# A change to a kernel

A Trainium2 kernel in raw Bass. Each change is traced through the code before it is run; then its result is given, and at the end why.

## The inputs

The reference program's inputs, by name, type and shape:

~~~text
x: float32 [6250, 64]
src: int32 [206250]
dst: int32 [206250]
edge_attr_16: float32 [206250, 16]
edge_attr_32: float32 [206250, 32]
L0_gnn_W1: float32 [80, 64]
L0_gnn_b1: float32 [64]
L0_gnn_Wres: float32 [64, 64]
L0_gnn_bres: float32 [64]
L1_gnn_Wq0: float32 [64, 64]
L1_gnn_bq0: float32 [64]
L1_gnn_Wk0: float32 [64, 64]
L1_gnn_bk0: float32 [64]
L1_gnn_Wv0: float32 [64, 64]
L1_gnn_bv0: float32 [64]
L1_gnn_We0: float32 [32, 64]
L1_gnn_Ws0: float32 [64, 64]
L1_gnn_bs0: float32 [64]
L1_gnn_Wq1: float32 [64, 64]
L1_gnn_bq1: float32 [64]
L1_gnn_Wk1: float32 [64, 64]
L1_gnn_bk1: float32 [64]
L1_gnn_Wv1: float32 [64, 64]
L1_gnn_bv1: float32 [64]
L1_gnn_We1: float32 [32, 64]
L1_gnn_Ws1: float32 [64, 64]
L1_gnn_bs1: float32 [64]
L1_gnn_Wq2: float32 [64, 64]
L1_gnn_bq2: float32 [64]
L1_gnn_Wk2: float32 [64, 64]
L1_gnn_bk2: float32 [64]
L1_gnn_Wv2: float32 [64, 64]
L1_gnn_bv2: float32 [64]
L1_gnn_We2: float32 [32, 64]
L1_gnn_Ws2: float32 [64, 64]
L1_gnn_bs2: float32 [64]
L1_gnn_prelu_a: float32 []
~~~

## The kernel

This version passes the check below. Parts that the changes do not touch are left out, as marked.

~~~python
import numpy as np
from contextlib import ExitStack
import concourse.bass as bass
# ... lines 4 to 9 stand in the diff
AX = mybir.AxisListType
BIG = 2.0 ** 99
EPS = 1e-5
T = 8
BE = 128 * T
BIAS = 6
W = 64
SL = 4
class Sizes:
    def __init__(self, n, e):
        self.n = n
        self.e = e
        self.blocks = -(-e // BE)
        self.blocks += self.blocks % 2
        self.tiles = -(-(n + 1 + W) // 128)
        self.nc = self.tiles * 128
        self.idle = n + 1
        self.peel = (self.blocks - 3) % 3
        self.smax = W + self.blocks + -(-(n + 1) // W) + 3 + 3
        assert self.idle + W <= self.nc and self.smax <= 512
class At:
# ... lines 31 to 37 left out
    def slot(self):
        return self.c % 3
    def times(self, k, add):
        return self.i * k + (self.c // 3 * k + add)
    def value(self):
        return self.i * 3 + self.c
# ... lines 44 to 47 left out
def build(nc, z, a, ctx):
    B, NCOL, NT, SM = z.blocks, z.nc, z.tiles, z.smax
    N = z.n
    def sb(name, shape, dt=F32):
        return ctx.enter_context(nc.sbuf_tensor(name, shape, dt))
    def pb(name, shape, dt=F32):
        return ctx.enter_context(nc.psum_tensor(name, shape, dt))
# ... lines 55 to 59 left out
    acc = sb("acc", [66, NCOL])
# ... lines 61 to 64 left out
    bd16 = sb("bd16", [128, T * 64])
    wkvq = sb("wkvq", [65, 3, 192])
    bd32 = sb("bd32", [128, 3, 256])
    wskip = sb("wskip", [65, 3, 64])
    pra = sb("pra", [128, 1])
    dn = sb("dn", [128, 2, 4, 2])
    ident = sb("ident", [128, 128])
    cmat = sb("cmat", [128, W])
    cmb = sb("cmb", [128, W], BF16)
    idb = sb("idb", [128, 128], BF16)
    e0 = sb("e0", [64, 1])
    f0 = sb("f0", [128, 1])
# ... lines 77 to 82 stand in the diff
    flf = sb("flf", [1, 2, B])
    wi = sb("wi", [1, 2, B], I32)
    pe_ = sb("pe_", [1, 4, B + 1])
    pcol = sb("pcol", [128, 2, 2])
    cmp_ = sb("cmp_", [128, 2, SM])
    dlh = sb("dlh", [128, 2, 128])
    ones = sb("ones", [128, 128])
    n3 = sb("n3", [1, 2, SM])
    stg = sb("stg", [128, SL, 4, 192])
    stq = sb("stq", [128, SL, 4, 192], BF16)
    rq = sb("rq", [128, SL, 4, 64])
    G = [sb(f"G{u}", [128, T, 128]) for u in range(3)]
    sdn = [sb(f"sdn{u}", [128, 3 * T], I32) for u in range(3)]
    ea = [sb(f"ea{u}", [128, 256]) for u in range(3)]
# ... lines 97 to 103 stand in the diff
    vals = [sb(f"vals{u}", [128, T, 66]) for u in range(3)]
    al = [sb(f"al{u}", [128, 2 * T]) for u in range(3)]
    tb = [sb(f"tb{u}", [16, 128]) for u in range(3)]
    flg = [sb(f"flg{u}", [16, 128]) for u in range(3)]
    Fs = sb("Fs", [16, 128])
    fw = [sb(f"fw{u}", [128, T, 8], BF16) for u in range(3)]
    cont = [sb(f"cont{u}", [128, 1]) for u in range(3)]
    cr = sb("cr", [128, 8], BF16)
    fm = sb("fm", [128, T, 2])
    onb = sb("onb", [1, W], BF16)
    cb = sb("cb", [1, 2, 4 * (T + 1)], BF16)
    lm = [sb(f"lm{u}", [128, T]) for u in range(3)]
    X = sb("X", [W, 2, T + 1])
    Mm = sb("Mm", [W, 2])
    Mb = sb("Mb", [W, 8], BF16)
    d1 = sb("d1", [128, T, 2])
    df = sb("df", [W, 2])
# ... lines 121 to 127 stand in the diff
    pG = pb("pG", [128, 512])
    pAT = pS[0:16, 0:128]
    pFb = pS[:, 128:144]
    pMn = pY[0:W, 0:4 * (T + 1)]
    pMe = pS[:, 256:256 + 6 * T]
    pFac = pG[0:66, 64:65]
# ... lines 134 to 138 left out
    def place(names):
        return {n: k + 1 for k, n in enumerate(names)}
    def row(v, m):
# ... lines 142 to 144 left out
    s_fl = sem("firsts_landed")
    s_o = sem("out_landed")
    su_V, su_P, su_G = sem("setup_V"), sem("setup_P"), sem("setup_G")
    NWL = 4 + T + 3 * (6 + 4 + 2) + 1
    W_ALL = 16 * NWL
    HB = B // 2
# ... lines 151 to 159 stand in the diff
        e.wait_ge(su_V, pSV["bd32"])
        e.dma_start(w1[0:64, :], a["W1"][0:64, :]).then_inc(s_w, 16)
        e.dma_start(w1[64:65, :], row(a["b1"], 1)).then_inc(s_w, 16)
        e.dma_start(wr[0:64, :], a["Wres"]).then_inc(s_w, 16)
        e.dma_start(wr[64:65, :], row(a["bres"], 1)).then_inc(s_w, 16)
        for j in range(T):
            e.dma_start(bd16[16 * j:16 * j + 16, 64 * j:64 * j + 64], a["W1"][64:80, :]).then_inc(s_w, 16)
        for l in range(3):
            for m, c in enumerate("kvq"):
                e.dma_start(wkvq[0:64, l, 64 * m:64 * m + 64], a[f"W{c}{l}"]).then_inc(s_w, 16)
                e.dma_start(wkvq[64:65, l, 64 * m:64 * m + 64], row(a[f"b{c}{l}"], 1)).then_inc(s_w, 16)
            for j in range(4):
                e.dma_start(bd32[32 * j:32 * j + 32, l, 64 * j:64 * j + 64], a[f"We{l}"]).then_inc(s_w, 16)
            e.dma_start(wskip[0:64, l, :], a[f"Ws{l}"]).then_inc(s_w, 16)
            e.dma_start(wskip[64:65, l, :], row(a[f"bs{l}"], 1)).then_inc(s_w, 16)
        e.dma_start(pra[:, :], a["prelu"].rearrange("(a m) -> a m", a=1).to_broadcast([128, 1])).then_inc(s_w, 16)
# ... lines 176 to 178 left out
    def pool_setup(e):
        e.memset(ident[:, :], 0.0).then_inc(su_G, 1)
        e.memset(cmat[:, :], 0.0).then_inc(su_G, 1)
        e.memset(e0[:, :], 0.0).then_inc(su_G, 1)
        e.memset(ones[:, :], 1.0).then_inc(su_G, 1)
        e.wait_ge(su_G, pSG["ones"])
        e.affine_select(out=ident[:, :], in_=ident[:, :], compare_op=ALU.not_equal, fill=1.0,
                        base=0, pattern=[[-1, 128]], channel_multiplier=1).then_inc(su_G, 1)
        e.affine_select(out=cmat[:, :], in_=cmat[:, :], compare_op=ALU.not_equal, fill=1.0,
# ... lines 188 to 193 stand in the diff
        e.wait_ge(su_G, pSG["hone"])
        e.memset(acc[:, :], 0.0).then_inc(su_G, 1)
    def vector_setup(e):
        e.memset(bd16[:, :], 0.0).then_inc(su_V, 1)
        e.memset(bd32[:, :, :], 0.0).then_inc(su_V, 1)
        e.wait_ge(su_G, pSG["iota"])
        e.tensor_copy(cmb[:, :], cmat[:, :]).then_inc(su_V, 1)
        e.tensor_copy(idb[:, :], ident[:, :]).then_inc(su_V, 1)
# ... lines 202 to 205 left out
        e.wait_ge(su_V, pSV["span"])
        e.tensor_scalar(wi[:, 1, :], wi[:, 0, :], 6, None, ALU.arith_shift_right).then_inc(su_V, 1)
        e.wait_ge(su_V, pSV["shift"])
        e.memset(pe_[:, :, :], 0.0).then_inc(su_V, 1)
        e.wait_ge(su_V, pSV["zero"])
        e.memset(pe_[:, 3, :], 1.0).then_inc(su_V, 1)
        e.wait_ge(su_V, pSV["one"])
        e.tensor_copy(pe_[:, 0, 0:B], wi[:, 1, :]).then_inc(su_V, 1)
        e.wait_ge(su_V, pSV["windows"])
        e.tensor_scalar(pe_[:, 0, 0:B], pe_[:, 0, 0:B], 1.0, None, ALU.add).then_inc(su_V, 1)
        e.wait_ge(su_V, pSV["windows1"])
        e.tensor_tensor_scan(pe_[:, 1, 1:B + 1], pe_[:, 3, 0:B], pe_[:, 0, 0:B], 0.0,
                             ALU.mult, ALU.add).then_inc(su_V, 1)
        e.wait_ge(su_V, pSV["scan"])
        e.scalar_tensor_tensor(pe_[:, 2, 0:B], pe_[:, 1, 0:B], -float(W), flf[:, 0, :],
                               ALU.mult, ALU.add).then_inc(su_V, 1)
        e.wait_ge(su_V, pSV["delta"])
        e.tensor_tensor(pe_[:, 0, 0:B - 1], pe_[:, 2, 1:B], pe_[:, 2, 0:B - 1], ALU.subtract).then_inc(su_V, 1)
        e.wait_ge(su_V, pSV["step"])
        e.memset(pe_[:, 0, B - 1:B], 0.0).then_inc(su_V, 1)
# ... lines 226 to 228 left out
        e.wait_ge(su_V, pSV["pcol"])
        for k in range(2):
            e.tensor_scalar(cmp_[0:HB, k, :], iof[0:HB, :], pcol[0:HB, 0, k:k + 1], None,
                            ALU.is_ge).then_inc(su_V, 1)
            e.tensor_scalar(dlh[0:HB, k, :], ones[0:HB, :], pcol[0:HB, 1, k:k + 1], None,
                            ALU.mult).then_inc(su_V, 1)
        e.wait_ge(su_P, pSP["g1"])
        e.wait_ge(su_V, pSV["f0"])
        e.scalar_tensor_tensor(bf[:, :], iof[:, :], float(W), pG[:, 0:SM], ALU.mult, ALU.add).then_inc(su_V, 1)
        e.wait_ge(su_V, pSV["base"])
        e.tensor_scalar(bf[:, :], bf[:, :], f0[:, 0:1], idle, ALU.add, ALU.min).then_inc(su_V, 1)
        e.tensor_scalar(cmp_[:, 0, :], pS[:, 0:SM], float(B), idle, ALU.is_ge, ALU.mult).then_inc(su_V, 1)
        e.wait_ge(su_V, pSV["over"])
        e.tensor_tensor(bf[:, :], bf[:, :], cmp_[:, 0, :], ALU.max).then_inc(su_V, 1)
        e.wait_ge(su_V, pSV["base2"])
        e.tensor_copy(tbl[:, 1, :], bf[:, :]).then_inc(su_V, 1)
        e.tensor_scalar(tbl[:, 0, :], pS[:, 0:SM], float(B - 1), None, ALU.min).then_inc(su_V, 1)
        e.tensor_scalar(n3[:, 0, :], iof[0:1, :], 3.0, 4.0 + z.peel, ALU.mult, ALU.add).then_inc(su_V, 1)
        e.wait_ge(su_V, pSV["n0"])
        e.tensor_scalar(n3[:, 0, :], n3[:, 0, :], pe_[:, 1, B:B + 1], None, ALU.is_le).then_inc(su_V, 1)
        e.wait_ge(su_V, pSV["n1"])
        e.tensor_reduce(n3[:, 1, 0:1], n3[:, 0, :], AX.X, ALU.add).then_inc(su_V, 1)
        e.wait_ge(su_V, pSV["n2"])
        e.tensor_copy(ntr[0:1, :], n3[:, 1, 0:1]).then_inc(su_V, 1)
        e.memset(pMe, 0.0).then_inc(su_V, 1)
        e.memset(onb[:, :], 1.0).then_inc(su_V, 1)
        e.memset(cb[:, :, :], 0.0).then_inc(su_V, 1)
        e.wait_ge(su_V, pSV["cb"])
# ... lines 257 to 262 stand in the diff
    def tensor_setup(e):
        e.wait_ge(su_V, pSV["step0"])
        e.wait_ge(su_G, pSG["iota"])
        for k in range(2):
            e.matmul(pQ[0:HB, k:k + 1], pe_[:, 1, 1 + k:B + 1:2], ones[0:1, 0:1],
                     start=True, stop=True).then_inc(su_P, 1)
            e.matmul(pQ[0:HB, 2 + k:3 + k], pe_[:, 0, k:B:2], ones[0:1, 0:1],
                     start=True, stop=True).then_inc(su_P, 1)
        e.matmul(pQ[:, 4:5], ones[0:1, :], flf[:, 0, 0:1], start=True, stop=True).then_inc(su_P, 1)
        e.wait_ge(su_V, pSV["dlh1"])
        for k in range(2):
            e.matmul(pS[:, 0:SM], ones[0:HB, :], cmp_[0:HB, k, :],
                     start=k == 0, stop=k == 1).then_inc(su_P, 1)
        for k in range(2):
            e.matmul(pG[:, 0:SM], dlh[0:HB, k, :], cmp_[0:HB, k, :],
# ... lines 278 to 284 left out
    def node_phase(name, kind, l, H, weights, lhs_n, kv, qt):
# ... lines 286 to 289 left out
        rows = 64 + H
        func = ACT.Relu if norm else ACT.Copy
        per = (1 if kv is None else 2) * 16
# ... lines 293 to 331 left out
        pV, pP, pA, pG_ = place(oV), place(oP), place(oA), place(oG)
# ... lines 333 to 353 left out
        def fold_P(e, c):
            u = c % 2
            ra, rb = (pS, pG)[u], (pQ, pY)[u]
            lhs = wr[:, :] if kind == "mean" else wskip[:, l, :]
            if c >= 2:
                e.wait_ge(own["V"], pV["val", c - 2])
            for j in range(tiles_of[c]):
                cols = slice(512 * c + 128 * j, 512 * c + 128 * j + 128)
                e.transpose(ra[:, rows * j:rows * j + rows], acc[0:rows, cols],
                            ident[0:rows, 0:rows]).then_inc(own["P"], 1)
            for j in range(tiles_of[c]):
                cols = slice(512 * c + 128 * j, 512 * c + 128 * j + 128)
                e.matmul(rb[:, 64 * j:64 * j + 64], hT[:, cols], lhs, start=True, stop=True).then_inc(own["P"], 1)
        def columns_P(e, c):
# ... lines 368 to 371 left out
            if c:
                e.wait_ge(own["A"], pA["col", c - 1])
            for j in range(tiles_of[c]):
                e.transpose(pE[2][0:64, 128 * j:128 * j + 128], WK[:, 4 * c + j, :],
                            ident[:, :]).then_inc(own["P"], 1)
        def rows_P(e, c):
            e.wait_ge(own["A"], pA["col", c])
            for h in range(0, tiles_of[c], 2):
                if c:
                    e.wait_ge(own["A"], pA["ev", c - 1, h])
# ... lines 382 to 401 left out
        def columns_A(e, c):
            e.wait_ge(own["P"], end_P("tr", c))
            e.activation(hT[0:64, 512 * c:512 * c + 128 * tiles_of[c]],
                         pE[2][0:64, 0:128 * tiles_of[c]], func).then_inc(own["A"], 1)
        def rows_A(e, c):
# ... lines 407 to 411 left out
            for h in range(0, tiles_of[c], 2):
                m = min(2, tiles_of[c] - h)
                e.wait_ge(own["P"], pP["mm", c, h + m - 1])
                e.activation(stg[:, g, h:h + m, 0:lhs_n],
                             pE[h // 2][:, 0:lhs_n * m].rearrange("p (t c) -> p t c", t=m),
                             ACT.Copy).then_inc(own["A"], 1)
            e.wait_ge(own["A"], pA["hi", c] - 1)
            e.activation(stq[:, g, 0:tiles_of[c], 0:64], stg[:, g, 0:tiles_of[c], lhs_n - 64:lhs_n],
                         ACT.Copy).then_inc(own["A"], 1)
        def sync(e):
            for c in range(NG):
                g = c % SL
                cover = slice(512 * c, 512 * c + 128 * tiles_of[c])
                if kv is not None:
                    e.wait_ge(own["A"], pA["hi", c] - 1)
# ... lines 427 to 431 left out
        def pool(e):
            for c in range(NG):
                e.wait_ge(own["P"], end_P("ftr", c))
                e.memset(acc[:, 512 * c:512 * c + 128 * tiles_of[c]], 0.0).then_inc(own["G"], 1)
# ... lines 436 to 446 left out
        def fold_V_ops(e, c):
# ... lines 448 to 454 left out
            e.tensor_scalar(den, pr[:, :, 64:64 + H], 1.0 if kind == "mean" else 1e-16, None,
                            ALU.max if kind == "mean" else ALU.add).then_inc(own["V"], 1)
# ... lines 457 to 459 left out
            e.tensor_tensor(
                tmp.rearrange("p t (h c) -> p t h c", h=H), pr[:, :, 0:64].rearrange("p t (h c) -> p t h c", h=H),
                den.unsqueeze(3).to_broadcast([128, m, H, 64 // H]), ALU.mult).then_inc(own["V"], 1)
            e.wait_ge(own["V"], pV["avg", c])
            e.tensor_tensor(val, tmp, skip, ALU.add).then_inc(own["V"], 1)
            e.wait_ge(own["V"], pV["val", c])
            if kind == "mean":
                e.scalar_tensor_tensor(xr, val, 0.0, xr, ALU.max, ALU.add).then_inc(own["V"], 1)
            elif kind == "last":
                e.tensor_tensor(xr, xr, val, ALU.add).then_inc(own["V"], 1)
            else:
                e.tensor_scalar(tmp, val, 0.0, pra[:, 0:1], ALU.min, ALU.mult).then_inc(own["V"], 1)
                e.wait_ge(own["V"], pV["neg", c])
                e.scalar_tensor_tensor(val, val, 0.0, tmp, ALU.max, ALU.add).then_inc(own["V"], 1)
        def norm_V_ops(e, n, fo):
            ts = slice(4 * fo[0], min(4 * fo[-1] + 4, NT))
            wide = [st[:, k, ts].unsqueeze(2).to_broadcast([128, ts.stop - ts.start, 64]) for k in range(4)]
            if folds:
                e.wait_ge(own["V"], pV[end_V, fo[-1]])
            e.tensor_reduce(st[:, 0, ts], XR[:, ts, :], AX.X, ALU.add).then_inc(own["V"], 1)
            e.wait_ge(own["V"], pV["sum", n])
            e.tensor_scalar(st[:, 0, ts], st[:, 0, ts], 1.0 / 64, None, ALU.mult).then_inc(own["V"], 1)
            e.wait_ge(own["V"], pV["mean", n])
            e.tensor_tensor(WK[:, ts, :], XR[:, ts, :], wide[0], ALU.subtract).then_inc(own["V"], 1)
            e.wait_ge(own["V"], pV["cen", n])
            e.tensor_tensor(SQ[:, ts, :], WK[:, ts, :], WK[:, ts, :], ALU.mult).then_inc(own["V"], 1)
            e.wait_ge(own["V"], pV["sq", n])
            e.tensor_reduce(st[:, 1, ts], SQ[:, ts, :], AX.X, ALU.add).then_inc(own["V"], 1)
            e.wait_ge(own["V"], pV["ssq", n])
            e.tensor_scalar(st[:, 1, ts], st[:, 1, ts], 1.0 / 64, EPS, ALU.mult, ALU.add).then_inc(own["V"], 1)
            e.wait_ge(own["A"], pA["std", n])
            e.reciprocal(st[:, 3, ts], st[:, 2, ts]).then_inc(own["V"], 1)
            e.wait_ge(own["V"], pV["rstd", n])
            e.tensor_tensor(WK[:, ts, :], WK[:, ts, :], wide[3], ALU.mult).then_inc(own["V"], 1)
        def rows_V(e, c):
# ... lines 495 to 498 left out
            e.wait_ge(own["A"], pA["hi", c])
            e.tensor_tensor(rr, src, hi, ALU.subtract).then_inc(own["V"], 1)
            e.wait_ge(own["V"], pV["rr", c])
            e.tensor_copy(mi, rr).then_inc(own["V"], 1)
            e.wait_ge(own["V"], pV["mi", c])
            e.tensor_tensor(lo, rr, mi, ALU.subtract).then_inc(own["V"], 1)
        done = {k: (own[k], len(o)) for k, o in zip("VPAG", (oV, oP, oA, oG))}
        part_end = [pV[end_V, c1 - 1] if folds else 0 for c0, c1 in parts]
        return dict(V=vector, P=tensor, A=scalar, G=pool, S=sync, done=done, tables=list(zip(s_t, stored)),
                    parts=[(own["V"], v) for v in part_end])
    spare = sem("spare")
    def edge_pass(name, kind, l, heads, qtab, kvtab, eat):
        H, C = heads, 64 // heads
        scale = 1.0 / float(np.sqrt(np.float32(C)))
        att = kind == "att"
        AR = 64 + H
        if att:
# ... lines 516 to 535 stand in the diff
        s_i = [sem(f"{name}_i{u}") for u in range(3)]
        s_e = [sem(f"{name}_e{u}") for u in range(3)]
        s_l = [sem(f"{name}_l{u}") for u in range(3)]
        s_g = [sem(f"{name}_g{u}") for u in range(3)]
# ... lines 540 to 546 stand in the diff
        def after(e, k, o, s):
            e.wait_ge(prog[k], val(k, o, s))
        def hold(e):
            e.sem_inc(spare, 1)
        def ge16(e, sems, per, s):
            e.wait_ge(sems[s.slot], s.times(16 * per, 16 * per))
        def v_O(e, s):
            u = s.slot
            ge16(e, s_i, 1, s)
            after(e, "P", "agg7", s - 3)
            return e.scalar_tensor_tensor(
# ... lines 558 to 563 stand in the diff
            return e.tensor_tensor(lm[u][:, :], sdn[u][:, T:2 * T], sdn[u][:, 2 * T:3 * T], ALU.not_equal)
        def v_cont(e, s):
            u, before = s.slot, (s - 1).slot
            if isinstance(s.i, int) and s.i == 0 and s.c == 0:
                return e.memset(cont[u][:, :], 0.0)
            ge16(e, s_i, 1, s - 1)
            return e.tensor_scalar(cont[u][:, :], sdn[before][:, 2 * T - 1:2 * T],
                                   bf[:, bass.ds(s.value(), 1)], None, ALU.is_equal)
# ... lines 572 to 578 stand in the diff
        def v_vj(e, s):
            u = s.slot
            return e.tensor_tensor(vj[u][:, :, :], G[u][:, :, 64:128],
                                   pE[u][:, :].rearrange("p (j c) -> p j c", c=64), ALU.add)
        def v_prod(e, s):
            after(e, "V", "kj", s)
            after(e, "P", "q15", s)
            return e.tensor_tensor(kj[:, :, :], kj[:, :, :], pQ[:, :].rearrange("p (j c) -> p j c", c=64), ALU.mult)
        def v_alpha(e, s):
            u = s.slot
            after(e, "V", "prod", s)
            return e.tensor_reduce(al[u][:, 0:H * T].rearrange("p (h j) -> p j h", h=H),
                                   kj[:, :, :].rearrange("p j (h c) -> p j h c", h=H), AX.X, ALU.add)
        def v_flag(e, s):
            u = s.slot
            after(e, "A", "tb", s)
            return e.tensor_tensor(flg[u][0:H * T, 1:128], tb[u][0:H * T, 0:127], tb[u][0:H * T, 1:128],
                                   ALU.subtract)
        def v_scan(e, s):
            u = s.slot
            after(e, "V", "flag", s)
            after(e, "P", "aT", s)
            return e.tensor_tensor_scan(Fs[0:H * T, :], flg[u][0:H * T, :], pAT[0:H * T, :], -BIG, ALU.add, ALU.max)
        def masked(e, s, out):
            return e.tensor_tensor(out, pFb[:, 0:H * T].rearrange("p (h j) -> p j h", h=H),
                                   lm[s.slot][:, :].unsqueeze(2).to_broadcast([128, T, H]), ALU.mult)
        def v_fhi(e, s):
            after(e, "P", "Fb", s)
            after(e, "V", "last", s)
            after(e, "P", f"Mn{T}", s - 3)
            return masked(e, s, fw[s.slot][:, :, 0:H])
        def v_fm(e, s):
            return masked(e, s, fm[:, :, 0:H])
        def v_flo(e, s):
            u = s.slot
# ... lines 614 to 617 left out
        def v_cr(e, s):
            u = s.slot
            after(e, "V", "cont", s)
            return e.tensor_scalar(cr[:, 0:3 * H], pme[:, T - 1, :], cont[u][:, 0:1], None, ALU.mult)
        def v_X(e, s):
            after(e, "P", f"Mn{T}", s)
            return e.tensor_reduce(X[:, 0:H, :], pmn.rearrange("p j (k h) -> p h j k", h=H), AX.X, ALU.add)
# ... lines 625 to 632 left out
        def v_df(e, s):
            after(e, "A", "fbw", s - 1)
            return e.tensor_tensor(df[:, 0:H], X[:, 0:H, T], Mm[:, 0:H], ALU.subtract)
        def v_d1(e, s):
            u = s.slot
            after(e, "P", f"Me{T - 1}", s)
# ... lines 639 to 643 left out
        def v_vals(e, s):
            u = s.slot
            after(e, "A", "w", s)
            after(e, "V", "vj", s)
            return e.tensor_tensor(
                vals[u][:, :, 0:64].rearrange("p j (h c) -> p j h c", h=H),
                vj[u][:, :, :].rearrange("p j (h c) -> p j h c", h=H),
                vals[u][:, :, 64:64 + H].unsqueeze(3).to_broadcast([128, T, H, C]), ALU.mult)
        base_of = {}
        def v_facc(e, s):
            base_of[s.c] = e.value_load(tbl[0:1, 1, bass.ds(s.value(), 1)], min_val=0, max_val=z.idle)
            after(e, "P", "agg7", s)
            after(e, "V", "acc", s - 1)
            c = acc[0:AR, bass.ds(base_of[s.c], 1)]
            return e.tensor_scalar(c, c, pFac[0:AR, :], None, ALU.mult)
        def v_acc(e, s):
            if att:
                after(e, "V", "facc", s)
            else:
                base_of[s.c] = e.value_load(tbl[0:1, 1, bass.ds(s.value(), 1)], min_val=0, max_val=z.idle)
                after(e, "V", "acc", s - 1)
# ... lines 665 to 697 stand in the diff
            after(e, "V", "alpha", s)
            hold(e)
            return e.transpose(pAT[0:H * T, :], al[u][:, 0:H * T], ident[:, :])
        def p_Fb(e, s):
            after(e, "V", "scan", s)
            hold(e)
            return e.transpose(pFb[:, 0:H * T], Fs[0:H * T, :], ident[0:H * T, 0:H * T])
        def p_Mc(e, s):
            after(e, "V", "X", s - 1)
            return e.matmul(pMn[:, 0:(T + 1) * 2 * H], onb[0:1, :], cb[0:1, H - 1, 0:(T + 1) * 2 * H],
                            start=True, stop=False)
        def p_Mf(e, s, j):
            u = s.slot
# ... lines 711 to 717 stand in the diff
            u = s.slot
# ... lines 719 to 725 stand in the diff
            u = s.slot
            if j == 0:
                after(e, "V", "Mlo", s)
                hold(e)
            return e.matmul(pme[:, j, :], OTs[u][0:W, j, :], Mb[:, 0:3 * H],
                            start=True, stop=True)
        def p_agg(e, s, j):
            u = s.slot
            if j == 0:
                if att:
                    after(e, "V", "vals", s)
                else:
                    after(e, "A", "relu", s)
                after(e, "V", "acc", s - 1)
            return e.matmul(pG[0:AR, 0:64], vals[u][:, j, 0:AR], O[u][:, j, :], start=j == 0, stop=j == T - 1)
        def p_fac(e, s):
            after(e, "A", "fbw", s)
            after(e, "V", "acc", s - 1)
            return e.matmul(pFac[0:AR, :], fb[:, 0:AR], e0[:, :], start=True, stop=True)
        def a_tb(e, s):
            u = s.slot
            ge16(e, s_l, NL, s)
            after(e, "V", "flag", s - 3)
            return e.activation(tb[u][0:H * T, :], dr[u][0:H * T, :], ACT.Identity, scale=BIG)
        def a_lb(e, s):
            u = s.slot
            after(e, "V", "last", s)
            after(e, "P", f"Mn{T}", s - 3)
            return e.activation(fw[u][:, :, 2 * H:3 * H], lm[u][:, :].unsqueeze(2).to_broadcast([128, T, H]),
                                ACT.Copy, scale=BIG)
# ... lines 756 to 768 stand in the diff
            return e.activation(
                fb[:, 0:64].rearrange("p (h c) -> p h c", h=H),
                df[:, 0:H].unsqueeze(2).to_broadcast([W, H, C]), ACT.Exp, scale=scale)
        def a_fbw(e, s):
            return e.activation(fb[:, 64:64 + H], df[:, 0:H], ACT.Exp, scale=scale)
        def a_w(e, s):
            u = s.slot
# ... lines 776 to 778 left out
        def a_relu(e, s):
            u = s.slot
            after(e, "P", "q15", s)
            after(e, "P", "agg7", s - 3)
            return e.activation(vals[u][:, :, 0:64], pE[u][:, :].rearrange("p (j c) -> p j c", c=64), ACT.Relu)
        def missing(e, k, t, first, last):
            t4 = t + BIAS
            n, m = pos[k][first], pos[k][last] + 1
            e.wait_ge(prog[k], t4.times(3 * K[k], 0) + t4.c % 3 * K[k] + n)
            e.sem_inc(prog[k], m - n)
        def vector_step(e, t, on):
            pV = prog["V"]
            zt, at, bt, ct = t + 2, t + 1, t, t - 1
# ... lines 792 to 799 stand in the diff
                    missing(e, "V", t, "acc", "acc")
                return
            if "Z" in on:
                v_cont(e, zt).then_inc(pV, 1)
                v_last(e, zt).then_inc(pV, 1)
            else:
                missing(e, "V", t, "cont", "last")
            if "B" in on:
# ... lines 808 to 811 left out
            else:
                missing(e, "V", t, "fhi", "cr")
            if "A" in on:
                v_kj(e, at).then_inc(pV, 1)
            else:
                missing(e, "V", t, "kj", "kj")
            if "B" in on:
# ... lines 819 to 823 left out
            else:
                missing(e, "V", t, "X", "df")
            if "A" in on:
                v_vj(e, at).then_inc(pV, 1)
            else:
                missing(e, "V", t, "vj", "vj")
            if "B" in on:
                v_d1(e, bt).then_inc(pV, 1)
                v_d(e, bt).then_inc(pV, 1)
            else:
                missing(e, "V", t, "d1", "d")
            if "B" in on:
                v_vals(e, bt).then_inc(pV, 1)
            else:
                missing(e, "V", t, "vals", "vals")
            if "A" in on:
                v_prod(e, at).then_inc(pV, 1)
                v_alpha(e, at).then_inc(pV, 1)
                v_flag(e, at).then_inc(pV, 1)
            else:
                missing(e, "V", t, "prod", "flag")
            if "C" in on:
                v_facc(e, ct).then_inc(pV, 1)
                v_acc(e, ct).then_inc(pV, 1)
            else:
                missing(e, "V", t, "facc", "acc")
            if "A" in on:
                v_scan(e, at).then_inc(pV, 1)
            else:
# ... lines 853 to 868 stand in the diff
                else:
                    missing(e, "P", t, "agg0", f"agg{T - 1}")
                if "A" in on:
                    for j in range(2 * T):
# ... lines 873 to 883 stand in the diff
                p_Mc(e, bt).then_inc(pP, 1)
                for j in range(T):
                    p_Mf(e, bt, j).then_inc(pP, 1)
                for j in range(T):
                    p_Mn(e, bt, j).then_inc(pP, 1)
                p_Mf(e, bt, T).then_inc(pP, 1)
# ... lines 890 to 900 stand in the diff
            else:
                missing(e, "P", t, "Me0", f"Me{T - 1}")
            if "C" in on:
                p_fac(e, ct).then_inc(pP, 1)
                for j in range(4):
                    p_agg(e, ct, j).then_inc(pP, 1)
            else:
                missing(e, "P", t, "fac", "agg3")
            if "A" in on:
                for j in range(2 * T):
                    p_q(e, at, j).then_inc(pP, 1)
            else:
                missing(e, "P", t, "q0", f"q{2 * T - 1}")
            if "C" in on:
                for j in range(4, T):
                    p_agg(e, ct, j).then_inc(pP, 1)
# ... lines 917 to 955 stand in the diff
                a_fbw(e, bt).then_inc(pA, 1)
            else:
                missing(e, "A", t, "w", "fbw")
            if "Z" in on:
                a_lb(e, zt).then_inc(pA, 1)
                a_Ob(e, zt).then_inc(pA, 1)
            else:
                missing(e, "A", t, "lb", "Ob")
        def count_of(e):
            return e.value_load(ntr[0:1, 0:1], min_val=1, max_val=(SM - 3 - z.peel) // 3)
        def val_end(k, n):
            return n * (3 * K[k]) + (BIAS + 4 + z.peel) * K[k]
        def vector(e, begin):
            for s, v in begin:
                e.wait_ge(s, v)
            e.sem_inc(prog["V"], (BIAS - 2) * K["V"])
            n = count_of(e)
            vector_step(e, At(0, -2), "Z")
# ... lines 974 to 982 left out
            vector_step(e, At(n, 3 + z.peel), "C")
            e.wait_ge(prog["V"], val_end("V", n))
            hold(e)
        def tensor(e, begin):
            for s, v in begin:
                e.wait_ge(s, v)
            e.sem_inc(prog["P"], (BIAS - 2) * K["P"])
            n = count_of(e)
            tensor_step(e, At(0, -2), "Z")
# ... lines 992 to 1000 left out
            tensor_step(e, At(n, 3 + z.peel), "C")
            e.wait_ge(prog["P"], val_end("P", n))
            hold(e)
        def scalar(e, begin):
            for s, v in begin:
                e.wait_ge(s, v)
            e.sem_inc(prog["A"], (BIAS - 2) * K["A"])
            n = count_of(e)
            scalar_step(e, At(0, -2), "Z")
# ... lines 1010 to 1018 left out
            scalar_step(e, At(n, 3 + z.peel), "C")
            e.wait_ge(prog["A"], val_end("A", n))
            hold(e)
        def block_of(e, s):
            return e.value_load(tbl[0:1, 0, bass.ds(s.value(), 1)], min_val=0, max_val=B - 1)
        def load_ids(e, s, b=None):
            u = s.slot
            b = block_of(e, s) if b is None else b
            if att:
                after(e, "V", "cont", s - 2)
                if not (isinstance(s.i, int) and s.c < 3):
                    hold(e)
                    ge16(e, s_g, T, s - 3)
            else:
                after(e, "V", "O", s - 3)
                hold(e)
# ... lines 1035 to 1041 stand in the diff
        def load_rest(e, s, b):
            u = s.slot
            if att:
                load_ea(e, s, b)
            base = e.value_load(tbl[0:1, 1, bass.ds(s.value(), 1)], min_val=0, max_val=z.idle)
# ... lines 1047 to 1052 stand in the diff
                    e.dma_start(dr[u][T * h:T * h + T, :],
                                a["dr"][bass.ds(b, 1)].rearrange("a p c -> (a p) c")).then_inc(s_l[u], 16)
        def every(e, begin, ready, f, do):
            for s, v in begin:
                e.wait_ge(s, v)
            n = count_of(e)
            first = [block_of(e, At(0, c)) for c in range(3)]
            for c in range(3):
                f(e, At(0, c), first[c])
# ... lines 1062 to 1070 left out
        def sync(e, begin, ready):
            def do(s, b, ids):
                if ids and att:
                    load_ids(e, s, b)
                load_rest(e, s, b)
            every(e, begin, ready, load_ids if att else lambda *x: None, do)
# ... lines 1077 to 1082 left out
        def gathers(e, s):
            u = s.slot
            ge16(e, s_i, 1, s)
            hold(e)
            after(e, "V", "vj", s - 3)
            hold(e)
            for j in range(T):
                e.indirect_dma_start(G[u][:, j, :], None, kvtab,
                                     bass.IndirectOffsetOnAxis(ap=sdn[u][:, j:j + 1], axis=0)).then_inc(s_g[u], 16)
# ... lines 1092 to 1100 left out
        return dict(V=vector, P=tensor, A=scalar, S=sync, G=pool if att else pool_ids)
# ... lines 1102 to 1105 left out
    for l in range(3):
        H = 2 if l < 2 else 1
# ... lines 1108 to 1112 left out
    before = [mean_end, att_end[0], att_end[1]]
# ... lines 1114 to 1156 left out
    def _(e):
        vector_setup(e)
        e.wait_ge(su_V, len(pSV))
        first["V"](e, [(s_x, 16)])
        mean_pass["V"](e, [(su_G, pSG["acc"]), first["done"]["V"]])
# ... lines 1162 to 1169 left out
    def _(e):
        tensor_setup(e)
        first["P"](e, [(su_G, pSG["hone"]), (s_w, W_ALL)])
        mean_pass["P"](e, [(s_w, W_ALL), first["done"]["V"], first["done"]["A"], (su_V, len(pSV))])
# ... lines 1174 to 1177 left out
def layout(x, src, dst, edge_attr_16, edge_attr_32, z):
    ep = z.blocks * BE
    out = {}
    xp = np.zeros((z.nc, 64), np.float32)
    xp[:z.n] = x
    out["x"] = xp
    s = np.zeros(ep, np.int32)
    s[:z.e] = src
    d = np.full(ep, z.n, np.int32)
    d[:z.e] = dst
    s3 = s.reshape(z.blocks, T, 128)
    d3 = d.reshape(z.blocks, T, 128)
    nx = np.full((z.blocks, T, 128), -1, np.int32)
# ... lines 1191 to 1196 stand in the diff
    e16 = np.zeros((ep, 16), np.float32)
    e16[:z.e] = edge_attr_16
    out["ea16"] = np.ascontiguousarray(e16.reshape(z.blocks, T, 128, 16).transpose(0, 1, 3, 2)).reshape(
        z.blocks, T * 16, 128)
    e32 = np.zeros((ep, 32), np.float32)
    e32[:z.e] = edge_attr_32
    out["ea32"] = np.ascontiguousarray(e32.reshape(z.blocks, 2, 4, 128, 32).transpose(0, 2, 4, 1, 3)).reshape(
        z.blocks, 128, 256)
    return out
def arrays_of(inputs, z):
    out = layout(*(np.asarray(inputs[k]) for k in ("x", "src", "dst", "edge_attr_16", "edge_attr_32")), z)
    for k in ("W1", "b1", "Wres", "bres"):
        out[k] = np.asarray(inputs["L0_gnn_" + k])
    for l in range(3):
        for k in ("Wq", "bq", "Wk", "bk", "Wv", "bv", "We", "Ws", "bs"):
            out[f"{k}{l}"] = np.asarray(inputs[f"L1_gnn_{k}{l}"])
    out["prelu"] = np.asarray(inputs["L1_gnn_prelu_a"]).reshape(1)
# ... lines 1214 to 1226 left out
~~~

## The check

Each version is built for the chip and then run in the instruction-level simulator with its race detector on. The run must end, and the outputs must be finite and agree with the reference within bounds. A version can fail by a data race, a semaphore race, a deadlock, NaN or inf, wrong values, a read of memory that it has not written, or a refusal by the build. The simulator fills memory that was never written with NaN and refuses most reads of bytes that still belong to an earlier tile.

## Change 1, to the kernel above

~~~diff
--- before.py
+++ after.py
@@ -4,6 +4,7 @@
 from concourse import mybir
 F32 = mybir.dt.float32
 I32 = mybir.dt.int32
+I16 = mybir.dt.int16
 BF16 = mybir.dt.bfloat16
 ALU = mybir.AluOpType
 ACT = mybir.ActivationFunctionType
@@ -77,6 +78,9 @@
     ioi = sb("ioi", [128, SM], I32)
     iof = sb("iof", [128, SM])
     bf = sb("bf", [128, SM])
+    pmi = sb("pmi", [128, 1], I32)
+    pmf = sb("pmf", [128, 1])
+    bfp = sb("bfp", [128, SM])
     tbl = sb("tbl", [128, 2, SM], I32)
     ntr = sb("ntr", [128, 1], I32)
     fl = sb("fl", [1, 2, B], I32)
@@ -97,7 +101,8 @@
     dr = [sb(f"dr{u}", [16, 128], I32) for u in range(3)]
     qw = [sb(f"qw{u}", [128, 128], BF16) for u in range(3)]
     O = [sb(f"O{u}", [128, T, W]) for u in range(3)]
-    Ob = [sb(f"Ob{u}", [128, T, 2, W], BF16) for u in range(3)]
+    Ob = [sb(f"Ob{u}", [128, T, W], BF16) for u in range(3)]
+    db = [sb(f"db{u}", [128, T * 128], I16) for u in range(3)]
     OTs = [sb(f"OTs{u}", [128, T, 128], BF16) for u in range(3)]
     kj = sb("kj", [128, T, 64])
     vj = [sb(f"vj{u}", [128, T, 64]) for u in range(3)]
@@ -121,7 +126,6 @@
     fb = sb("fb", [W, 66])
     dd = sb("dd", [128, T, 2])
     pE = [pb(f"pE{u}", [128, T * 64]) for u in range(3)]
-    pOT = pb("pOT", [128, T * 128], BF16)
     pY = pb("pY", [128, 512])
     pQ = pb("pQ", [128, 512])
     pS = pb("pS", [128, 512])
@@ -151,9 +155,10 @@
     pSV = place(["bd16", "bd32", "cmb", "idb", "iof", "flf", "span", "shift", "zero", "one", "windows",
                  "windows1", "scan", "delta", "step", "step0", "pcol", "f0", "cmp0", "dlh0", "cmp1", "dlh1",
                  "base", "base1", "over", "base2", "tbase", "tblock", "n0", "n1", "n2", "ntr", "me0", "onb",
-                 "cb", "cbh0", "cbh1"] + [f"flg{u}" for u in range(3)] + [f"one{u}" for u in range(3)])
+                 "cb", "cbh0", "cbh1", "rowf", "row64", "rowbase"] + [f"qz{u}" for u in range(3)]
+                + [f"flg{u}" for u in range(3)] + [f"one{u}" for u in range(3)])
     pSP = place(["t0", "d0", "t1", "d1", "f0", "s0", "s1", "g0", "g1"])
-    pSG = place(["ident0", "cmat0", "e00", "ones", "ident", "cmat", "e0", "iota", "hone", "acc"])
+    pSG = place(["ident0", "cmat0", "e00", "ones", "ident", "cmat", "e0", "row", "iota", "hone", "acc"])
     idle = float(z.idle)
     def sync_setup(e):
         e.dma_start(XR[:, :, :], a["x"].rearrange("(t p) c -> p t c", p=128)).then_inc(s_x, 16)
@@ -188,6 +193,7 @@
                         base=-127, pattern=[[128, W]], channel_multiplier=1).then_inc(su_G, 1)
         e.affine_select(out=e0[:, :], in_=e0[:, :], compare_op=ALU.not_equal, fill=1.0,
                         base=0, pattern=[[1, 1]], channel_multiplier=1).then_inc(su_G, 1)
+        e.iota(pmi[:, :], pattern=[[0, 1]], base=0, channel_multiplier=1).then_inc(su_G, 1)
         e.iota(ioi[:, :], pattern=[[1, SM]], base=0, channel_multiplier=0).then_inc(su_G, 1)
         e.wait_ge(su_G, pSG["iota"])
         e.memset(hT[64:65, :], 1.0).then_inc(su_G, 1)
@@ -257,6 +263,13 @@
         for h in range(2):
             e.memset(cb[:, h, 0:(T + 1) * (2 * h + 2)].rearrange(
                 "p (j m) -> p j m", m=2 * h + 2)[:, :, 0:h + 1], -BIG).then_inc(su_V, 1)
+        e.tensor_copy(pmf[:, :], pmi[:, :]).then_inc(su_V, 1)
+        e.wait_ge(su_V, pSV["rowf"])
+        e.tensor_scalar(pmf[W:128, :], pmf[W:128, :], -float(W), None, ALU.add).then_inc(su_V, 1)
+        e.wait_ge(su_V, pSV["row64"])
+        e.tensor_scalar(bfp[:, :], bf[:, :], pmf[:, 0:1], None, ALU.add).then_inc(su_V, 1)
+        for u in range(3):
+            e.memset(qw[u][W:128, 64:128], 0.0).then_inc(su_V, 1)
         for u in range(3):
             e.memset(flg[u][:, :], 0.0).then_inc(su_V, 1)
             e.memset(vals[u][:, :, 64:66], 1.0).then_inc(su_V, 1)
@@ -516,20 +529,19 @@
             order = {
                 "V": ["Z cont", "Z last", "B fhi", "B fm", "B flo", "B cr", "A kj", "B X", "B Mhi", "B Mm",
                       "B Mlo", "B df", "A vj", "B d1", "B d", "B vals", "A prod", "A alpha",
-                      "A flag", "C facc", "C acc", "A scan", "Z O"],
+                      "A flag", "C facc", "C acc", "A scan", "Z O", "Z OT"],
                 "P": ["B Fb", "B Mc"] + [f"B Mf{j}" for j in range(T)] + [f"B Mn{j}" for j in range(T)]
-                     + [f"B Mf{T}", f"B Mn{T}"] + [f"A OT{m}" for m in range(T)]
-                     + [f"B Me{j}" for j in range(T)] + ["C fac"] + [f"C agg{j}" for j in range(4)]
+                     + [f"B Mf{T}", f"B Mn{T}"] + [f"B Me{j}" for j in range(T)] + ["C fac"] + [f"C agg{j}" for j in range(4)]
                      + [f"A q{j}" for j in range(2 * T)] + [f"C agg{j}" for j in range(4, T)]
-                     + ["Z e0", "A aT", "Z e1"],
-                "A": ["A tb", "A OTs", "B w", "B fb", "B fbw", "Z lb", "Z Ob"],
+                     + [f"Z e{j}" for j in range(4)] + ["A aT"] + [f"Z e{j}" for j in range(4, T)],
+                "A": ["A tb", "B w", "B fb", "B fbw", "Z lb", "Z Ob"],
             }
         else:
             order = {
-                "V": ["Z O", "C acc"],
-                "P": ["A e0"] + [f"B agg{j}" for j in range(T)] + [f"A q{j}" for j in range(2 * T)]
-                     + [f"Z OT{m}" for m in range(T)],
-                "A": ["Z Ob", "A relu", "Z OTs"],
+                "V": ["Z O", "Z OT", "C acc"],
+                "P": [f"A e{g}" for g in range(4)] + [f"B agg{j}" for j in range(T)]
+                     + [f"A q{j}" for j in range(2 * T)],
+                "A": ["A relu"],
             }
         lead = {"Z": 2, "A": 1, "B": 0, "C": -1}
         prog = {k: sem(f"{name}_{k}") for k in "VPA"}
@@ -540,7 +552,8 @@
         stage = {k: {o[2:]: o[0] for o in order[k]} for k in order}
         pos = {k: {o[2:]: n for n, o in enumerate(order[k])} for k in order}
         K = {k: len(order[k]) for k in order}
-        NL = 4 if att else 2
+        NL = 5 if att else 3
+        e_end = f"e{T - 1}" if att else "e3"
         def val(k, o, s):
             t4 = s + (BIAS - lead[stage[k][o]])
             return t4.times(3 * K[k], 0) + (t4.c % 3) * K[k] + pos[k][o] + 1
@@ -558,6 +571,12 @@
                 O[u][:, :, :], sdn[u][:, T:2 * T].unsqueeze(2).to_broadcast([128, T, W]),
                 bf[:, bass.ds(s.value(), 1)],
                 iof[:, 0:W].unsqueeze(1).to_broadcast([128, T, W]), ALU.subtract, ALU.is_equal)
+        def v_OT(e, s):
+            u = s.slot
+            ge16(e, s_l, NL, s)
+            after(e, "P", f"Me{T - 1}" if att else "q15", s - 3)
+            return e.tensor_scalar(OTs[u][:, :, :].rearrange("p j m -> p (j m)"), db[u][:, :],
+                                   bfp[:, bass.ds(s.value(), 1)], None, ALU.is_equal)
         def v_last(e, s):
             u = s.slot
             ge16(e, s_i, 1, s)
@@ -572,7 +591,7 @@
         def v_kj(e, s):
             u = s.slot
             ge16(e, s_g, T, s)
-            after(e, "P", "e1", s)
+            after(e, "P", e_end, s)
             after(e, "V", "alpha", s - 1)
             return e.tensor_tensor(kj[:, :, :], G[u][:, :, 0:64],
                                    pE[u][:, :].rearrange("p (j c) -> p j c", c=64), ALU.add)
@@ -665,33 +684,28 @@
             after(e, "P", "agg7", s)
             c = acc[0:AR, bass.ds(base_of[s.c], W)]
             return e.tensor_tensor(c, c, pG[0:AR, 0:64], ALU.add)
-        def p_e0(e, s):
-            u = s.slot
-            ge16(e, s_e, 1, s)
+        def p_e(e, s, j):
+            u = s.slot
+            if j == 0:
+                ge16(e, s_e, 1, s)
+                if att:
+                    after(e, "V", "vj", s - 3)
+                else:
+                    after(e, "A", "relu", s - 3)
+            g = slice(32 * (j % 4), 32 * (j % 4) + 32)
             if att:
-                after(e, "V", "vj", s - 3)
-                return e.matmul(pE[u][:, 0:256], ea[u][:, 0:128], bd32[:, l, :], start=True, stop=True)
-            after(e, "A", "relu", s - 3)
-            return e.matmul(pE[u][:, :], ea[u][:, 0:128], bd16[:, :], start=True, stop=False)
-        def p_e1(e, s):
-            u = s.slot
-            return e.matmul(pE[u][:, 256:512], ea[u][:, 128:256], bd32[:, l, :], start=True, stop=True)
-        def p_OT(e, s, m):
-            u = s.slot
-            if m == 0:
-                after(e, "A", "Ob", s)
-                hold(e)
-            return e.transpose(pOT[:, 128 * m:128 * m + 128], Ob[u][:, m, :, :].rearrange("p a b -> p (a b)"), idb[:, :])
+                return e.matmul(pE[u][:, 64 * j:64 * j + 64], ea[u][g, 128 * (j // 4):128 * (j // 4) + 128],
+                                bd32[g, l, 64 * (j % 4):64 * (j % 4) + 64], start=True, stop=True)
+            return e.matmul(pE[u][:, 128 * j:128 * j + 128], ea[u][g, 0:128],
+                            bd16[g, 128 * j:128 * j + 128], start=True, stop=False)
         def p_q(e, s, n):
             u = s.slot
             j, k = n // 2, n % 2
             if n == 0:
-                after(e, "A", "OTs", s)
-                ge16(e, s_l, NL, s)
+                after(e, "V", "OT", s)
                 hold(e)
             out = pQ if att else pE[u]
-            rows = W if k else 128
-            return e.matmul(out[:, 64 * j:64 * j + 64], OTs[u][0:rows, j, :], qw[u][0:rows, 64 * k:64 * k + 64],
+            return e.matmul(out[:, 64 * j:64 * j + 64], OTs[u][:, j, :], qw[u][:, 64 * k:64 * k + 64],
                             start=att and k == 0, stop=k == 1 if att else n == 2 * T - 1)
         def p_aT(e, s):
             u = s.slot
@@ -711,7 +725,7 @@
             if j == 0:
                 after(e, "A", "Ob", s)
                 hold(e)
-            lhs = cmb[:, :] if j == T else Ob[u][:, j, 0, :]
+            lhs = cmb[:, :] if j == T else Ob[u][:, j, :]
             rhs = cr[:, 2 * H:3 * H] if j == T else fw[u][:, j, 2 * H:3 * H]
             return e.matmul(pmn[:, j, 0:H], lhs, rhs, start=False, stop=False)
         def p_Mn(e, s, j):
@@ -719,7 +733,7 @@
             if j == 0:
                 after(e, "V", "cr", s)
                 hold(e)
-            lhs = cmb[:, :] if j == T else Ob[u][:, j, 0, :]
+            lhs = cmb[:, :] if j == T else Ob[u][:, j, :]
             rhs = cr[:, 0:2 * H] if j == T else fw[u][:, j, 0:2 * H]
             return e.matmul(pmn[:, j, :], lhs, rhs, start=False, stop=j == T)
         def p_Me(e, s, j):
@@ -756,13 +770,8 @@
         def a_Ob(e, s):
             u = s.slot
             after(e, "V", "O", s)
-            after(e, "P", f"Mn{T}" if att else "OT7", s - 3)
-            return e.activation(Ob[u][:, :, :, :], O[u][:, :, :].unsqueeze(2).to_broadcast([128, T, 2, W]), ACT.Copy)
-        def a_OTs(e, s):
-            u = s.slot
-            after(e, "P", "OT7", s)
-            after(e, "P", "Me7" if att else "q15", s - 3)
-            return e.activation(OTs[u][:, :, :], pOT[:, :].rearrange("p (a b) -> p a b", a=T), ACT.Copy)
+            after(e, "P", f"Mn{T}", s - 3)
+            return e.activation(Ob[u][:, :, :], O[u][:, :, :], ACT.Copy)
         def a_fb(e, s):
             after(e, "V", "df", s)
             after(e, "P", "fac", s - 1)
@@ -792,8 +801,9 @@
             if not att:
                 if "Z" in on:
                     v_O(e, zt).then_inc(pV, 1)
+                    v_OT(e, zt).then_inc(pV, 1)
                 else:
-                    missing(e, "V", t, "O", "O")
+                    missing(e, "V", t, "O", "OT")
                 if "C" in on:
                     v_acc(e, ct).then_inc(pV, 1)
                 else:
@@ -853,16 +863,18 @@
                 missing(e, "V", t, "scan", "scan")
             if "Z" in on:
                 v_O(e, zt).then_inc(pV, 1)
-            else:
-                missing(e, "V", t, "O", "O")
+                v_OT(e, zt).then_inc(pV, 1)
+            else:
+                missing(e, "V", t, "O", "OT")
         def tensor_step(e, t, on):
             pP = prog["P"]
             zt, at, bt, ct = t + 2, t + 1, t, t - 1
             if not att:
                 if "A" in on:
-                    p_e0(e, at).then_inc(pP, 1)
+                    for j in range(4):
+                        p_e(e, at, j).then_inc(pP, 1)
                 else:
-                    missing(e, "P", t, "e0", "e0")
+                    missing(e, "P", t, "e0", "e3")
                 if "B" in on:
                     for j in range(T):
                         p_agg(e, bt, j).then_inc(pP, 1)
@@ -873,11 +885,6 @@
                         p_q(e, at, j).then_inc(pP, 1)
                 else:
                     missing(e, "P", t, "q0", f"q{2 * T - 1}")
-                if "Z" in on:
-                    for j in range(T):
-                        p_OT(e, zt, j).then_inc(pP, 1)
-                else:
-                    missing(e, "P", t, "OT0", f"OT{T - 1}")
                 return
             if "B" in on:
                 p_Fb(e, bt).then_inc(pP, 1)
@@ -890,11 +897,6 @@
                 p_Mn(e, bt, T).then_inc(pP, 1)
             else:
                 missing(e, "P", t, "Fb", f"Mn{T}")
-            if "A" in on:
-                for j in range(T):
-                    p_OT(e, at, j).then_inc(pP, 1)
-            else:
-                missing(e, "P", t, "OT0", f"OT{T - 1}")
             if "B" in on:
                 for j in range(T):
                     p_Me(e, bt, j).then_inc(pP, 1)
@@ -917,39 +919,32 @@
             else:
                 missing(e, "P", t, "agg4", f"agg{T - 1}")
             if "Z" in on:
-                p_e0(e, zt).then_inc(pP, 1)
-            else:
-                missing(e, "P", t, "e0", "e0")
+                for j in range(4):
+                    p_e(e, zt, j).then_inc(pP, 1)
+            else:
+                missing(e, "P", t, "e0", "e3")
             if "A" in on:
                 p_aT(e, at).then_inc(pP, 1)
             else:
                 missing(e, "P", t, "aT", "aT")
             if "Z" in on:
-                p_e1(e, zt).then_inc(pP, 1)
-            else:
-                missing(e, "P", t, "e1", "e1")
+                for j in range(4, T):
+                    p_e(e, zt, j).then_inc(pP, 1)
+            else:
+                missing(e, "P", t, "e4", f"e{T - 1}")
         def scalar_step(e, t, on):
             pA = prog["A"]
             zt, at, bt = t + 2, t + 1, t
             if not att:
-                if "Z" in on:
-                    a_Ob(e, zt).then_inc(pA, 1)
-                else:
-                    missing(e, "A", t, "Ob", "Ob")
                 if "A" in on:
                     a_relu(e, at).then_inc(pA, 1)
                 else:
                     missing(e, "A", t, "relu", "relu")
-                if "Z" in on:
-                    a_OTs(e, zt).then_inc(pA, 1)
-                else:
-                    missing(e, "A", t, "OTs", "OTs")
                 return
             if "A" in on:
                 a_tb(e, at).then_inc(pA, 1)
-                a_OTs(e, at).then_inc(pA, 1)
-            else:
-                missing(e, "A", t, "tb", "OTs")
+            else:
+                missing(e, "A", t, "tb", "tb")
             if "B" in on:
                 a_w(e, bt).then_inc(pA, 1)
                 a_fb(e, bt).then_inc(pA, 1)
@@ -1035,7 +1030,7 @@
             e.dma_start(sdn[u][:, :], a["sdn"][bass.ds(b, 1)].rearrange("a p c -> (a p) c")).then_inc(s_i[u], 16)
         def load_ea(e, s, b):
             u = s.slot
-            after(e, "P", "e1" if att else "e0", s - 3)
+            after(e, "P", e_end, s - 3)
             if not att:
                 hold(e)
             e.dma_start(ea[u][:, 0:eat.shape[2]], eat[bass.ds(b, 1)].rearrange("a p c -> (a p) c")).then_inc(s_e[u], 16)
@@ -1047,6 +1042,9 @@
             after(e, "P", "q15", s - 3)
             e.dma_start(qw[u][0:W, :], qtab[bass.ds(base, W), 0:128]).then_inc(s_l[u], 16)
             e.dma_start(qw[u][W:128, 0:64], qtab[bass.ds(base, W), 128:192]).then_inc(s_l[u], 16)
+            after(e, "V", "OT", s - 3)
+            hold(e)
+            e.dma_start(db[u][:, :], a["d16"][bass.ds(b, 1), :].to_broadcast([128, T * 128])).then_inc(s_l[u], 16)
             if att:
                 after(e, "A", "tb", s - 3)
                 for h in range(2):
@@ -1191,6 +1189,7 @@
     nx[:, :, :127] = d3[:, :, 1:]
     out["sdn"] = np.ascontiguousarray(np.concatenate([s3, d3, nx], axis=1).transpose(0, 2, 1))
     out["dr"] = np.ascontiguousarray(d3)
+    out["d16"] = np.ascontiguousarray(d.view(np.int16)[::2]).reshape(z.blocks, BE)
     dfl = d.reshape(z.blocks, BE)
     out["dst_first"] = np.ascontiguousarray(dfl[:, 0]).reshape(1, -1)
     out["dst_last"] = np.ascontiguousarray(dfl[:, -1]).reshape(1, -1)
~~~

### Trace

1. Hunks in order.
- `I16` is added.
- SBUF gains `pmi`, `pmf`, `bfp` and int16 `db{u}`; `Ob{u}` loses its doubled dim.
- PSUM tensor `pOT` goes.
- `pSV` gains `rowf`, `row64`, `rowbase` and three `qz`; `pSG` gains `row`.
- Pool setup gains an iota; Vector setup gains `pmf`/`bfp` arithmetic and memsets of `qw[u][W:128, 64:128]`.
- The order tables move OT to Vector, drop PE OT and ACT OTs, and split `e` into 8 (att) or 4 (mean) matmuls.
- `NL` becomes 5 or 3; `e_end` is `e7` or `e3`.
- New `v_OT`; `v_kj` waits on `e_end`; `p_e` replaces `p_e0`/`p_e1`; `p_q` uses 128 rows for both k.
- `Mf`/`Mn` index `Ob` in 3-D; `a_Ob` shrinks; `a_OTs` goes.
- The three step functions and their `missing` ranges follow.
- `load_ea` waits on `e_end`; `load_rest` loads `db`; the layout adds `d16`.

2. Setup: does `pmi` exist before `tensor_copy(pmf, pmi)`? The Pool iota is the eighth increment and `iota` the ninth. Vector has already waited `su_G >= pSG["iota"]` = 9, and 9 needs the `row` increment. The copy is followed by a wait on `rowf`, the subtraction on partitions 64 to 127 by a wait on `row64`, then `bfp`. The last write of `bf` was waited for under `base2`. Added names are 3 + 3 and added increments are 1 + 1 + 1 + 3, in matching order. `wait_ge(su_V, len(pSV))` covers all of them for Vector, and the tensor `mean_pass` waits for the same count before it reads `qw`.

3. Is `OTs` the old transpose? Row p holds `d == base + p` for p < 64 and `base + p - 64` above, because `pmf[W:128]` loses 64. That equals the transpose of the doubled one-hot. `d16` takes the low half of each int32 via `[::2]`; a node id below 32768 survives, and float32 compares it exactly. The operands (int16 SBUF tensor, [P,1] float32 scalar, bf16 SBUF output) are types Vector can read and write.

4. `p_q` with k=1 now reads `qw[u][64:128, 64:128]`. The DMAs write `[0:W, 0:128]` and `[W:128, 0:64]`, so only the `qz` memsets fill that corner, with zeros. The additional rows contribute 0. `p_q` waits on `V OT` of s, and `v_OT` waited for all of `s_l`, which includes both `qw` DMAs. The dropped direct wait is therefore carried by Vector.

5. Counts on `s_l`: mean has two `qw` plus one `db`, total 3 = `NL`. Att adds two `dr` DMAs, total 5 = `NL`. For s=3, slot 0, the att wait is 160. The next loads of slot 0 wait for `q15` and `OT` of s-3, and OT itself waited for the full count, so another load cannot supply a missing increment.

6. Deadlock: at att step t, `v_OT(t+2)` needs the loads of t+2. These need `q15(t-1)` from step t-2, `OT(t-1)` from step t-3 and `tb(t-1)` from step t-2. It also needs `Me7(t-1)` from PE step t-1, which waits for Vector `Mlo` of step t-1. All lie earlier. First trip: `At(0,-2)` runs Z for s=0, and the `s-3` wait of `v_OT` is met by the initial `(BIAS-2)*K` credit. The last step, "C" only, uses `missing(..., "O", "OT")`, contiguous in the table. In mean, `OT(t+2)` needs `q15(t-1)` from step t-2, also earlier.

7. Reuse of `Ob` and `OTs`: `a_Ob` waits on `Mn8` of s-3, the last reader in PE order. `v_OT` waits on `Me7` (att) or `q15` (mean) of s-3. The mean pass no longer reads `Ob`, so its missing ACT entry leaves no consumer.

8. Now `p_e` in the mean pass. Operands: `g` is 0:32, 32:64, 64:96, 96:128. `bd16` has rows 16j to 16j+15 nonzero in columns 64j to 64j+63, so rows 32g to 32g+31 cover exactly columns 128g to 128g+127. The product blocks are right and the start partitions 0/32/64/96 are legal.

9. Are the written-bits still right for the accumulation on top? `pE[u]` is `[128, 512]` float32, 2 KiB, one bank. Each call has `start=True, stop=False`:
- e0 clears the bank's bits and sets columns 0..127.
- e1 clears the whole bank's bits and sets 128..255.
- e2 clears again and sets 256..383.
- e3 clears again and sets 384..511.

The Trainium skill's PSUM page says that a first matmul clears the bits of the whole 2 KiB bank over the quadrants written, not only its own columns. After e3, columns 0..383 hold e data with bits clear.

10. `p_q` follows with `out = pE[u]` and `start=att and k == 0`, which is False in mean. q0 (j=0, k=0) writes columns 0..63 with the bit clear, so it overwrites e0's product and sets the bit. q1 adds to that. The same happens for j=1..5. For j=6 and 7 (columns 384..511) the bits are set and q adds correctly. `a_relu` then reads `relu(q)` instead of `relu(q + e)` in six of eight edge tiles. This occurs at s=0, at any middle s and at the last. The old code issued one `start=True` matmul over all 512 columns, so its bits were all set. By that page's rule the values stay finite, but edge attributes vanish for three quarters of the edges, which reaches `acc` and the outputs.

11. Does att suffer the same? There e blocks are `start=True, stop=True`, and nothing accumulates onto `pE`; `pQ` restarts for each j and adds k=1 at once. Cleared bits keep data. Values hold.

12. Another suspicion on the same lines: e0..e3 use different row tiles (rows 0, 32, 64, 96) and write one bank in the same quadrants, with no wait between. The skill's PSUM page says that two TensorE writes from different row tiles of one tiling mode into one bank and quadrant collide. This is a true chip hazard in both passes. Whether the race detector treats consecutive matmuls on one queue that way is not shown by the code; if so, it would stop the run before values are compared.

13. Remaining places: `load_ea` waits for `e3` or `e7`, the last reader of `ea`. `v_kj` waits for `e7`. SBUF growth is about 3 KiB for `db` against `Ob`, plus at most 2 KiB for `bfp`; the total cannot be formed. The declaration of `d16` is left out.

14. Weighing: by the PSUM page's rule the lost edge term in the mean pass is certain on every schedule, since it follows from PE program order and the bank-wide clear. The row-tile conflict is a second fault that may be reported earlier, with less certainty. The forecast is that the run ends with finite but wrong outputs.

Verdict before the run: it gives wrong values (chance of passing: 6 in 100).

### Result

The version failed with a data race.

~~~text
PsumBankConflict: PSUM bank conflict (core 0): PE WRITE(pE0) and the earlier PE WRITE(pE0) both use PSUM bank 0, partitions 0-31, and nothing orders them: the earlier instruction is PE instruction #110 and engine PE is only synchronized with PE instructions through #109. PSUM collision: two Tensor Engine matmuls from different row tiles (stationary operands at SBUF partitions 0 and 32, tiling mode 32x128) write the same PSUM bank quadrant (partitions 0-127 and 0-127) without ordering. The PE array runs different row tiles of one tiling mode concurrently; on trn2 this is NRT error 1004 (PSUM_COLLISION) at 4 or more fp32 columns per matmul and silently wrong sums at 1-2 columns.
Prior Instruction I-8834 :  PE Matmult wait:S[m_A]>=3 out=[dt.float32@pE0_set:[[512, 128], [1, 128]]] in=[dt.float32@bd16_set:[[512, 32], [1, 128]], dt.float32@ea0_set:[[256, 32], [1, 128]]] start_tensor_calc=True stop_tensor_calc=False tile_size=(32, 128) tile_position=(0, 0)  update:S[m_P]++1
Current Instruction I-8835 :  PE Matmult out=[dt.float32@pE0_set+128:[[512, 128], [1, 128]]] in=[dt.float32@bd16_set+16512:[[512, 32], [1, 128]], dt.float32@ea0_set+8192:[[256, 32], [1, 128]]] start_tensor_calc=True stop_tensor_calc=False tile_size=(32, 128) tile_position=(32, 0)  update:S[m_P]++1
~~~

## Trying a fix

Step 12 found this fault: PE instruction #110 is mean-pass e0, with its operands at partition 0; the current one is e1, at 32. Both write `pE0` and nothing orders them. Step 9's repeated `start=True` is mended too, and each e matmul waits for its predecessor.

~~~diff
--- before.py
+++ after.py
@@ -693,4 +693,6 @@
                 else:
                     after(e, "A", "relu", s - 3)
+            else:
+                after(e, "P", f"e{j - 1}", s)
             g = slice(32 * (j % 4), 32 * (j % 4) + 32)
             if att:
@@ -698,5 +700,5 @@
                                 bd32[g, l, 64 * (j % 4):64 * (j % 4) + 64], start=True, stop=True)
             return e.matmul(pE[u][:, 128 * j:128 * j + 128], ea[u][g, 0:128],
-                            bd16[g, 128 * j:128 * j + 128], start=True, stop=False)
+                            bd16[g, 128 * j:128 * j + 128], start=j == 0, stop=False)
         def p_q(e, s, n):
             u = s.slot
~~~

Every wait names an increment already issued on PE, so it adds no cycle. It also covers e4 after e3 in att, across aT. With one bank clear at e0, e1 to e3 overwrite and set their own columns, and q then adds everywhere. No count or space changes. The remaining risks are extra register-valued waits on PE and a second fault in the new `OT` path or the unprinted `d16` declaration. Chance of passing: 85 in 100.

The patched version passed the check.

The run confirms that the patch passes the check; the patched version was not run on a chip. It cures both faults: each row-tile write now waits for its predecessor, and only the mean `e0` starts the group. The attention waits and the `start=j == 0` line were never tested alone. No other printed place needs the same repair.

## Why change 1 failed

The deciding rule is the one in the Trainium skill's PSUM page: different row tiles may not access one PSUM bank at the same time, and software has to order them. Queue order does not order row tiles of one tiling mode, as these are. Before the change the edge products used all 128 operand rows, so they formed a single row tile.

The mean pass also relies on the same page's rule on written-bits: a matmul without a start adds only where the bit is set.

The same fault would arise on a chip: the message gives error 1004 at four or more fp32 columns per matmul, and these write 128. This kernel on a chip: not run.

The trace in hindsight. Step 14 went wrong. Step 12 had the exact pair of row tiles, but step 14 ranked it below wrong values, with "less certainty". Step 12 had left open whether the race detector accepts queue order between two PE instructions. The check names races, and the `p_e` of the change has no wait after j == 0, so the missing order was as certain as the lost bits and met at the second matmul, before any output is compared.

Step 8 is true as far as it goes: the starts 0/32/64/96 are legal. What four row tiles do to one bank was asked only in step 12. Step 7 has a harmless slip: `Mn8` reads `cmb`, not `Ob`; the last reader of `Ob` is `Mn7`, which a wait on `Mn8` also covers.

Steps 9 and 10 describe a real second fault by the PSUM page. The failing run stopped before values, so no run showed it alone. The patched version lacks it, since only j == 0 starts and the later blocks keep the bits already set.

To carry over. When a full-height matmul is split into slices of fewer operand rows, check whether slices form different row tiles of one tiling mode that write the same PSUM bank and quadrant; disjoint columns and PE queue order do not protect them. This check reports such an unordered pair of one tiling mode before it compares any value.
